# A change to a kernel

A Trainium2 kernel in raw Bass. Each change is traced through the code before it is run; then its result is given, and at the end why.

## The inputs

From the reference program:

~~~python
kernel_name = 'mk_decoder_preln_d1_seqx_r8_90e990'
~~~

The reference program's inputs, by name, type and shape:

~~~text
x: float32 [1, 1024, 128]
ctx_1024: float32 [1, 6404, 128]
L0_attn_down_w: float32 [128, 64]
L0_attn_down_b: float32 [64]
L0_attn_up_w: float32 [64, 128]
L0_attn_up_b: float32 [128]
L0_attn_norm1_w: float32 [64]
L0_attn_norm2_w: float32 [128]
L0_attn_qkv1_w: float32 [32, 96]
L0_attn_qkv1_b: float32 [96]
L0_attn_proj1_w: float32 [32, 32]
L0_attn_proj1_b: float32 [32]
L0_attn_rpb1: float32 [19, 8]
L0_attn_qkv2_w: float32 [32, 96]
L0_attn_qkv2_b: float32 [96]
L0_attn_proj2_w: float32 [32, 32]
L0_attn_proj2_b: float32 [32]
L0_attn_rpb2: float32 [39, 8]
L0_attn_ffn_w1: float32 [128, 256]
L0_attn_ffn_b1: float32 [256]
L0_attn_ffn_w2: float32 [256, 128]
L0_attn_ffn_b2: float32 [128]
L0_xattn_Wq: float32 [128, 128]
L0_ffn_router_w: float32 [128, 8]
L0_ffn_router_b: float32 [8]
L0_ffn_sw1: float32 [128, 256]
L0_ffn_sb1: float32 [256]
L0_ffn_sw2: float32 [256, 128]
L0_ffn_sb2: float32 [128]
L0_ffn_rw1: float32 [8, 128, 256]
L0_ffn_rb1: float32 [8, 256]
L0_ffn_rw2: float32 [8, 256, 128]
L0_ffn_rb2: float32 [8, 128]
~~~

## The kernel

This version passes the check below. Parts that the changes do not touch are left out, as marked.

~~~python
from contextlib import ExitStack
import concourse.bass as bass
from concourse import mybir
# ... lines 4 to 9 stand in the diff
P = 128
T = 1024
D = 128
NT = T // P
HALVES = 2
TH = NT // HALVES
CH = T // HALVES
DI = 64
C = DI // 2
HD = 4
HID = 256
# ... lines 21 to 26 stand in the diff
BRANCHES = (dict(w=10, groups=2, windows=(52, 51)), dict(w=20, groups=4, windows=(27, 25)))
for _b in BRANCHES:
# ... lines 29 to 38 left out
BIAS_COLS = BIAS_SEL + 2 * P
BIAS_LOW, BIAS_MASK, BIAS_ROWS = 32, 36, 37
# ... lines 41 to 51 left out
L_CAUSAL = L_FOLD + 96
L_ROUTER = L_CAUSAL + P
# ... lines 54 to 67 stand in the diff
        def sem(name):
            return stack.enter_context(nc.semaphore(name))
        ps = stack.enter_context(nc.psum_tensor("ps", [P, 8, 512], F32))
        x_sb = sb("x_sb", [P, NT, D])
        first_sb = sb("first_sb", [P, DI + P + P])
        down_sb, ident = first_sb[:, 0:DI + P], first_sb[:, DI + P:DI + 2 * P]
# ... lines 74 to 76 left out
        late_sb = sb("late_sb", [P, NL])
        fold_sb = late_sb[:, L_FOLD:L_CAUSAL]
        causal_sb = late_sb[:, L_CAUSAL:L_ROUTER]
# ... lines 80 to 86 stand in the diff
        upb_sb = sb("upb_sb", [DI, D])
        qkvw_sb = sb("qkvw_sb", [C + 1, QKV + P])
        moe_w1_sb = sb("moe_w1_sb", [P, EX, HID])
        moe_w2_sb = sb("moe_w2_sb", [P, EX, NC, D])
        moe_b2_sb = sb("moe_b2_sb", [EX, D])
# ... lines 92 to 102 left out
        xn = sb("xn", [P, NT, D])
        xs = sb("xs", [P, NT, D])
        xi = sb("xi", [P, NT, DI])
        xi2 = sb("xi2", [P, NT, DI])
# ... lines 107 to 110 left out
        qkv20 = [sb(f"qkv20_{h}", [P, BRANCHES[1]["w"], 32]) for h in range(2)]
        prod = [sb(f"prod{b['w']}", [P, HD + 1, n]) for b, n in zip(BRANCHES, elems)]
# ... lines 113 to 118 left out
        xcT = sb("xcT", [P, 1100])
# ... lines 120 to 130 left out
        xl = [sb(f"xl_{h}", [P, TH, D]) for h in range(2)]
# ... lines 132 to 141 left out
        mv3 = sb("mv3", [P, NT, 2])
        rstd4 = sb("rstd4", [P, NT])
        lg = [sb(f"lg_{h}", [P, TH, E]) for h in range(2)]
        lmx = [sb(f"lmx_{h}", [P, TH]) for h in range(2)]
        lsum = [sb(f"lsum_{h}", [P, TH]) for h in range(2)]
# ... lines 147 to 153 stand in the diff
        pr_cols = pr[:].rearrange("p a n -> p (a n)")
        ctx_sb = pr_cols[:, 0:T + D]
        ctxT_sb, wqT_sb, wqc = ctx_sb[:, 0:T], ctx_sb[:, T:T + D], pr_cols[:, T + D:T + 2 * D]
        winT = [hid[0:C + 1].rearrange("p a c n -> p (a c n)")[:, 0:HALVES * XCOLS],
                prT[0:C + 1].rearrange("p a n -> p (a n)")[:, 0:HALVES * XCOLS]]
# ... lines 159 to 177 left out
        ld_late = sem("ld_late")
        ld_w1 = sem("ld_w1")
        ld_moe = sem("ld_moe")
# ... lines 181 to 183 left out
        cleared = sem("cleared")
# ... lines 185 to 188 left out
        xf_high_ready = sem("xf_high_ready")
# ... lines 190 to 214 left out
        wv_ready = [sem("wv10_ready"), sem("wv20_ready")]
        va_ready = [sem("va10_ready"), sem("va20_ready")]
        wv_ps = [sem("wv10_ps"), sem("wv20_ps")]
# ... lines 218 to 226 left out
        xc_tok_ps = sem("xc_tok_ps")
        xp_ready = sem("xp_ready")
# ... lines 229 to 255 left out
        x2_ready = sem("x2_ready")
        stats3 = sem("stats3")
        rstd4_ready = sem("rstd4_ready")
        xf_ready = sem("xf_ready")
        xfT_ps = sem("xfT_ps")
        xfT_ready = sem("xfT_ready")
        lg_ps = sem("lg_ps")
        lg_ready = sem("lg_ready")
# ... lines 264 to 266 left out
        wT_ready = sem("wT_ready")
        b2_ps = sem("b2_ps")
        moe_h_ps = sem("moe_h_ps")
# ... lines 270 to 275 stand in the diff
        def qkv_part(b, h, c):
            if b == 0:
                return qkv10[h][:, c]
            nh = BRANCHES[1]["nh"]
            return qkv20[h][:, :, c * nh:(c + 1) * nh]
# ... lines 281 to 286 left out
        def window_out(b, h):
            return ps[:, 4 * h + 1 - b, 0:(HD + 1) * BRANCHES[b]["w"] * BRANCHES[b]["nh"]]
# ... lines 289 to 298 stand in the diff
        def output_cols(h, e, t):
            if (h, e) == LAST:
                return ps[:, 4 + t, 0:D]
            return ps[:, slot_bank(slot(h, e)), t * D:(t + 1) * D]
# ... lines 303 to 307 left out
        def pT_parts(t):
            if t < 4:
                return [("act" if t % 2 else "dve", 0, t + 1)]
            return [("dve", 0, 4), ("act", 4, t + 1)]
# ... lines 312 to 336 left out
        def _(sp):
            for n, part in enumerate(PARTS):
                cols = slice(part.start * P, part.stop * P)
                sp.dma_start(x_sb[:, part, :], x[:, part, :]).then_inc(ld_x[n], 16)
                sp.dma_start(xT_sb[:, cols], xT[:, cols]).then_inc(ld_xT[n], 16)
                if n == 0:
                    sp.dma_start(consts_sb[:], consts).then_inc(ld_vec, 16)
            sp.wait_ge(bias_clear, 1)
            sp.dma_start(bias_sb[0:BIAS_HIGH, :], bias[0:BIAS_HIGH, :]).then_inc(ld_bias, 16)
            sp.dma_start(bias_sb[BIAS_LOW:BIAS_ROWS, :], bias[BIAS_HIGH:, :]).then_inc(ld_bias, 16)
            sp.dma_start(ctx_sb, ctx).then_inc(ld_ctx, 16)
            sp.dma_start(moe_w1_sb[:], moe_w1).then_inc(ld_w1, 16)
# ... lines 349 to 358 stand in the diff
        def _(pool):
            steps = [0]
            def step(ins):
                steps[0] += 1
                ins.then_inc(pool_step, 1)
            def settle():
                pool.wait_ge(pool_step, steps[0])
            step(pool.memset(minus_half[:], -0.5))
            pool.memset(pu[0][:], 0.0).then_inc(cleared, 1)
            pool.memset(pu[1][:], 0.0).then_inc(cleared, 1)
# ... lines 369 to 382 left out
            def xn_tiles():
                pool.wait_ge(rstd0_ready, 2)
                for t in range(NT):
                    pool.tensor_scalar(xn[:, t, :], x_sb[:, t, :], mv[:, t, 0:1], rstd0[:, t:t + 1],
                                       ALU.subtract, ALU.mult).then_inc(xn_ready, 1)
# ... lines 388 to 391 left out
            def w1_low(a):
# ... lines 393 to 397 left out
                n = EX // W1_CUTS
                e = slice(a * n, (a + 1) * n)
                pool.tensor_tensor(w1_lo[:, e], moe_w1_sb[:, e], w1_hi[:, e].bitcast(F32),
                                   ALU.subtract).then_inc(w1_low_ready, 1)
            def clear():
                pool.memset(ox[1][:], 0.0).then_inc(cleared, 1)
                pool.memset(ox[0][:], 0.0).then_inc(cleared, 1)
                for h in range(HALVES):
                    pool.memset(wts[h][:], 1.0).then_inc(cleared, 1)
            def narrow():
                pool.wait_ge(ld_down, 16)
# ... lines 409 to 414 stand in the diff
            def xs_add(h):
                hs = slice(h * TH, (h + 1) * TH)
                pool.wait_ge(xp_ready, h + 1)
# ... lines 418 to 420 left out
                pool.tensor_tensor(xs[:, hs, :], xs[:, hs, :], xp[h][:], ALU.add).then_inc(xs_ready, 1)
# ... lines 422 to 430 left out
            rstd1_pow(1)
            xs_begin()
# ... lines 433 to 438 stand in the diff
            w1_low(0)
            w1_low(1)
# ... lines 441 to 443 left out
            rstd4_pow(2)
            rstd4_pow(3)
# ... lines 446 to 455 stand in the diff
            src = ps[0:C, 2 + 2 * b:4 + 2 * b, :].rearrange("p a n -> p (a n)")
            if h == 0:
# ... lines 458 to 460 left out
        def _(act):
# ... lines 462 to 465 left out
            def downc_copy():
                act.wait_ge(setup_ps, 1)
                act.activation(downc[:], ps[:, 7, 0:DI], ACT.Copy).then_inc(downc_ready, 1)
# ... lines 469 to 499 left out
            def pu_copy():
                act.wait_ge(setup_ps, 2)
                act.wait_ge(cleared, 2)
                for b in range(2):
                    for g in range(4):
                        r = slice(32 * g, 32 * g + 32)
                        act.activation(pu[b][r, g, :], ps[r, 0, 128 * b:128 + 128 * b], ACT.Copy).then_inc(pu_ready, 1)
                act.activation(out_bias[:], ps[:, 0, 256:257], ACT.Identity,
                               bias=cols_sb[:, V_UPB:V_UPB + 1]).then_inc(out_bias_ready, 1)
            def v_copy():
                act.wait_ge(v_ps, 1)
                act.activation(v_sb[:].rearrange("p (a t) d -> p a (t d)", a=2), ps[:, 6:8, :],
                               ACT.Copy).then_inc(v_ready, 1)
            def window_exp(b, h):
                act.wait_ge(sc_ready[b], h + 1)
                act.activation(sc[b], sc[b], ACT.Exp).then_inc(exp_ready[b], 1)
            def ox_copy(b, h):
                br = BRANCHES[b]
                w, n = br["w"], br["nh"] * HD
                act.wait_ge(vn_ready[b], h + 1)
                act.wait_ge(cleared, 4)
                if h:
                    act.wait_ge(ot_ps[b], h)
                for g in range(br["groups"]):
                    r = slice(g * br["slots"], (g + 1) * br["slots"])
                    act.activation(ox[b][r, 0:w, g * n:(g + 1) * n], vn[b][r].rearrange("p (i c) -> p i c", c=n),
                                   ACT.Copy).then_inc(ox_ready[b], 1)
            def ot_copy(b, h):
# ... lines 528 to 530 left out
                act.activation(ot[b][:], ps[:, bank(h, 1 - b), 0:ot[b].shape[1]], ACT.Copy).then_inc(ot_ready[b], 1)
            def xc20_copy(h):
# ... lines 533 to 536 left out
                for a in range(2):
# ... lines 538 to 540 left out
                    act.activation(dst[:, 2 * a:2 * a + 2], src, ACT.Identity,
                                   bias=out_bias[:, 0:1]).then_inc(xc20_ready, 1)
# ... lines 543 to 551 left out
            def ffn_gelu(h, c):
                act.wait_ge(ffn_h_ps, h * NC + c + 1)
                act.activation(ffn_hid[h][:, c, :], ps[:, bank(h, c), :], ACT.Gelu,
                               bias=cols_sb[:, V_B1 + c:V_B1 + c + 1]).then_inc(ffn_h_ready, 1)
# ... lines 556 to 558 left out
            def softmax(t):
                h = t // TH
                act.wait_ge(max_ready, t + 1)
                if t >= 2:
                    act.wait_ge(pT_ps, parts_before(t - 1))
                n = P * (t + 1)
                act.activation(pr[:, t % 2, 0:n], score_cols(t), ACT.Exp, bias=nmx[:, t:t + 1],
                               scale=rstd3[h][:, t % TH:t % TH + 1],
                               accum_out=den[:, t:t + 1]).then_inc(p_ready, 1)
            def pT_copy(t):
                for n, (engine, a, z) in enumerate(pT_parts(t)):
                    if engine == "act":
                        act.wait_ge(pT_ps, parts_before(t) + n + 1)
                        if t >= 2:
                            act.wait_ge(pv_ps, t - 1)
                        else:
                            act.wait_ge(qkv_ps[1], 2 * HALVES)
                        act.activation(prT[:, t % 2, a * P:z * P], ps[:, pT_bank(t, n), 0:(z - a) * P],
                                       ACT.Copy).then_inc(pT_act, 1)
            def xfT_copy(h, n):
# ... lines 579 to 581 left out
                act.activation(xfT[h][:, a * P:z * P], ps[:, at, k * P:(k + z - a) * P],
                               ACT.Copy).then_inc(xfT_ready, 1)
            def xf_high(h, n):
# ... lines 585 to 588 left out
                act.activation(xf_hi[h][:, a * P:z * P], ps[:, at, k * P:(k + z - a) * P],
                               ACT.Copy).then_inc(xf_high_ready, 1)
            def router_exp(h):
                act.wait_ge(lg_ready, h + 1)
# ... lines 593 to 601 stand in the diff
                else:
                    act.wait_ge(qkv_ps[0], HALVES)
                i = V_EB1 + e * NC + c
                act.activation(hid[:, k % DEEP, c, :], ps[:, c, :], ACT.Gelu,
                               bias=cols_sb[:, i:i + 1]).then_inc(moe_h_ready, 1)
# ... lines 607 to 651 left out
            xfT_copy(0, 1)
# ... lines 653 to 707 stand in the diff
        def _(dve):
            steps = [0]
            def step(ins):
                steps[0] += 1
                ins.then_inc(dve_step, 1)
            def settle():
                dve.wait_ge(dve_step, steps[0])
# ... lines 715 to 810 left out
            def window_values(b, h):
# ... lines 812 to 814 left out
                values = window_out(b, h).rearrange("p (d r) -> p d r", d=HD + 1)
# ... lines 816 to 865 left out
            def pT_copy(t):
                for n, (engine, a, z) in enumerate(pT_parts(t)):
                    if engine == "dve":
                        dve.wait_ge(pT_ps, parts_before(t) + n + 1)
                        if t >= 2:
                            dve.wait_ge(pv_ps, t - 1)
                        else:
                            dve.wait_ge(qkv_ps[1], 2 * HALVES)
                        dve.tensor_copy(prT[:, t % 2, a * P:z * P],
                                        ps[:, pT_bank(t, n), 0:(z - a) * P]).then_inc(pT_dve, 1)
# ... lines 876 to 883 left out
            def x2_moments(t):
                h = t // TH
                dve.wait_ge(x2_ready, t + 1)
                step(dve.bn_stats(st2[h][:, t % TH, :], x2[h][:, t % TH, :]))
                settle()
                dve.bn_aggr(mv3[:, t, :], st2[h][:, t % TH, :]).then_inc(stats3, 1)
# ... lines 890 to 909 left out
            def router(h):
                dve.wait_ge(lexp_ready, h + 1)
                step(dve.tensor_reduce(lsum[h][:], lg[h][:], AX.X, ALU.add))
                settle()
                step(dve.reciprocal(lmx[h][:], lsum[h][:]))
                settle()
                step(dve.tensor_tensor(lg[h][:], lg[h][:], spread(lmx[h][:], 2, E), ALU.mult))
                settle()
                for op, dst in ((ALU.is_gt, gt[h]), (ALU.is_equal, eq[h])):
                    step(dve.tensor_tensor(dst[:].rearrange("p t (e f) -> p t e f", e=E), spread(lg[h][:], 2, E),
                                           spread(lg[h][:], 3, E), op))
                settle()
                step(dve.tensor_tensor(eq[h][:], eq[h][:], spread(tri_sb, 1, TH), ALU.mult))
                settle()
                step(dve.tensor_tensor(gt[h][:], gt[h][:], eq[h][:], ALU.add))
# ... lines 925 to 940 stand in the diff
                                  ALU.add).then_inc(moe_taken, TH)
            def moe_add(h, e):
                n = slot(h, e)
                if e == 1:
# ... lines 945 to 951 stand in the diff
                        dve.wait_ge(last_ps, t + 1)
                    dve.scalar_tensor_tensor(acc[:, g, :], output_cols(h, e, t), wts[h][:, t, e:e + 1],
                                             acc[:, g, :], ALU.mult, ALU.add).then_inc(moe_taken, 1)
# ... lines 955 to 1040 left out
            xf_low(0, 1)
            x1_moments(1)
# ... lines 1043 to 1067 stand in the diff
            x2_moments(7)
# ... lines 1069 to 1089 stand in the diff
        def _(pe):
            def mm(dst, lhs, rhs, start=True, stop=True):
                return pe.matmul(dst, lhs, rhs, start=start, stop=stop)
            def idle_columns(n):
                pe.wait_ge(cleared, 1)
                zeros = pu[0][:].rearrange("p i d -> p (i d)")
                for _ in range(n):
                    mm(ps[:, 6, :], zeros[:, 0:P], zeros)
            def centre():
                pe.wait_ge(ld_down, 16)
                mm(ps[:, 7, 0:DI], down_sb[:, DI:DI + P], down_sb[:, 0:DI]).then_inc(setup_ps, 1)
# ... lines 1101 to 1282 left out
            def columns_copied(t, n):
                before = [e for u in range(t) for e, _, _ in pT_parts(u)] + [e for e, _, _ in pT_parts(t)[:n]]
                if before.count("act"):
                    pe.wait_ge(pT_act, before.count("act"))
                if before.count("dve"):
                    pe.wait_ge(pT_dve, before.count("dve"))
# ... lines 1289 to 1298 left out
            def values(t):
                columns_copied(t, len(pT_parts(t)))
                if t == 0:
                    pe.wait_ge(v_ready, 1)
                if t % TH:
                    pe.wait_ge(x2_ready, t)
                for k in range(t + 1):
                    last = mm(value_cols(t), prT[:, t % 2, k * P:(k + 1) * P], v_sb[:, k, :],
                              start=(k == 0), stop=(k == t))
                last.then_inc(pv_ps, 1)
            def xf_columns(t):
                pe.wait_ge(xf_ready, t + 1)
# ... lines 1311 to 1317 left out
                pe.transpose(ps[:, at, n * P:(n + 1) * P], xl[t // TH][:, t % TH, :], ident).then_inc(xfT_ps, 1)
            def router_logits(h):
                pe.wait_ge(xfT_ready, 2 * (h + 1))
                pe.wait_ge(ld_late, 16)
# ... lines 1322 to 1331 stand in the diff
            def expert_bias(h):
# ... lines 1333 to 1343 stand in the diff
                if k == 0:
                    pe.wait_ge(w1_low_ready, W1_CUTS)
                    pe.wait_ge(p_ready, TH)
                else:
                    pe.wait_ge(moe_h_ready, NC * (k - 1) + c + 1)
                cols = slice(c * P, (c + 1) * P)
                mm(ps[:, c, :], w1_hi[:, e, cols], xf_hi[h][:], stop=False)
                mm(ps[:, c, :], w1_lo[:, e, cols], xf_hi[h][:], start=False, stop=False)
                if e == 0:
# ... lines 1353 to 1372 stand in the diff
                                  moe_w2_sb[:, e, c, :], start=(c == 0), stop=(c == NC - 1))
                    if (h, e) == LAST:
                        last.then_inc(last_ps, 1)
                    elif t == TH - 1:
                        last.then_inc(moe_ps, 1)
# ... lines 1378 to 1454 left out
            xf_columns(3)
            ffn_output(1)
# ... lines 1457 to 1542 stand in the diff
    import numpy as np
    import concourse.bacc as bacc
    from concourse.bass_utils import run_bass_kernel_spmd
    a = {n: np.asarray(v) for n, v in inputs.items()}
    f = np.float32
    def attn(name):
        return a["L0_attn_" + name]
    def moe(name):
        return a["L0_ffn_" + name]
# ... lines 1552 to 1554 left out
    bias = np.zeros((BIAS_ROWS, BIAS_COLS), f)
# ... lines 1556 to 1576 left out
    slot = np.arange(P)
# ... lines 1578 to 1581 left out
    arrays = {
# ... lines 1583 to 1586 left out
        "consts": np.concatenate([np.tile(rows, (P, 1)), cols], 1),
        "proj_up": np.stack([np.stack([np.tile(attn(f"proj{n}_w").T, (1, 4)) for n in (1, 2)], 1),
                             attn("up_w").reshape(2, C, D).transpose(1, 0, 2)], 1),
        "up_w": attn("up_w"),
        "qkv_w": np.concatenate([grouped(1, 2), np.pad(grouped(2, 4).reshape(C + 1, 4, 24), ((0, 0), (0, 0), (0, 8)))
# ... lines 1592 to 1606 stand in the diff
~~~

## The check

Each version is built for the chip and then run in the instruction-level simulator with its race detector on. The run must end, and the outputs must be finite and agree with the reference within bounds. A version can fail by a data race, a semaphore race, a deadlock, NaN or inf, wrong values, a read of memory that it has not written, or a refusal by the build. The simulator fills memory that was never written with NaN and refuses most reads of bytes that still belong to an earlier tile.

## Change 1, to the kernel above

~~~diff
--- before.py
+++ after.py
@@ -4,6 +4,8 @@
 F32 = mybir.dt.float32
 F32R = mybir.dt.float32r
 BF16 = mybir.dt.bfloat16
+I32 = mybir.dt.int32
+U32 = mybir.dt.uint32
 ALU = mybir.AluOpType
 ACT = mybir.ActivationFunctionType
 AX = mybir.AxisListType
@@ -21,6 +23,11 @@
 NC = HID // P
 E = 8
 EX = E + 1
+TOP = 2
+ST = TOP * 4 + E - 1
+SG = 4
+TW = HID + NC * D + NC
+RING = 4
 QKV = 3 * C
 DEEP = 3
 MASKED = -(2.0 ** 100)
@@ -54,14 +61,16 @@
 L_TRI = L_ROUTER + E
 L_FFN1 = L_TRI + E * E
 L_FFN2 = L_FFN1 + HID
-NL = L_FFN2 + HID
+L_TILES = L_FFN2 + HID
+L_STEPS = L_TILES + ST
+NL = L_STEPS + 4
 def spread(ap, axis, n):
     ap = ap.unsqueeze(axis)
     shape = list(ap.shape)
     shape[axis] = n
     return ap.broadcast_to(shape)
 def decoder_layer(nc, x, xT, ctx, first, consts, proj_up, up_w, qkv_w, bias, late, moe_w1, moe_w2,
-                  moe_b2, out):
+                  moe_b2, moe_tile, rows_dram, mix_dram, out):
     with ExitStack() as stack:
         def sb(name, shape, dt=F32):
             return stack.enter_context(nc.sbuf_tensor(name, shape, dt))
@@ -80,7 +89,9 @@
         router_sb = late_sb[:, L_ROUTER:L_TRI]
         tri_sb = late_sb[:, L_TRI:L_FFN1]
         ffn_w1_sb = late_sb[:, L_FFN1:L_FFN2]
-        ffn_w2_sb = late_sb[:, L_FFN2:NL].rearrange("p (c n) -> p c n", c=NC)
+        ffn_w2_sb = late_sb[:, L_FFN2:L_TILES].rearrange("p (c n) -> p c n", c=NC)
+        tiles_sb = late_sb[:, L_TILES:L_STEPS]
+        steps_sb = late_sb[:, L_STEPS:NL]
         proj_up_sb = sb("proj_up_sb", [C, 2, 2, D])
         projT_sb = proj_up_sb[:, 0]
         up_sb = proj_up_sb[:, 1]
@@ -147,7 +158,33 @@
         gt = [sb(f"gt_{h}", [P, TH, E * E]) for h in range(2)]
         eq = [sb(f"eq_{h}", [P, TH, E * E]) for h in range(2)]
         wts = [sb(f"wts_{h}", [P, TH, EX]) for h in range(2)]
-        wT = [sb(f"wT_{h}", [EX, CH]) for h in range(2)]
+        wT = [sb("wT", [EX, CH])] * 2
+        chosen16 = sb("chosen16", [P, TH + 1, E], BF16)
+        tri16 = sb("tri16", [P, P], BF16)
+        ones16 = sb("ones16", [P, P], BF16)
+        picks = sb("picks", [P, TOP, TH, E])
+        picked = xi[:].rearrange("p t d -> p (t d)")[:, 0:TOP * TH * E].rearrange("p (k t e) -> p k t e", k=TOP, t=TH)
+        gates = sb("gates", [P, TOP, TH])
+        spare = xi2[:].rearrange("p t d -> p (t d)")
+        over = spare[:, 0:4 * E].rearrange("p (e n) -> p e n", n=4)
+        size = sb("size", [P, E])
+        sizes = spare[:, 4 * E:4 * E + E * E].rearrange("p (e f) -> p e f", f=E)
+        begin = sb("begin", [P, E])
+        end = sb("end", [P, E])
+        place = sb("place", [P, TH, E])
+        place_f = sb("place_f", [P, TOP, TH])
+        place_u = sb("place_u", [P, TOP, TH], U32)
+        past = spare[:, 128:128 + ST * E].rearrange("p (j e) -> p j e", e=E)
+        tile_f = sb("tile_f", [P, ST])
+        tile_i = sb("tile_i", [P, ST], I32)
+        free20 = prod[1][:].rearrange("p d n -> p (d n)")
+        xg = free20[:, 0:ST * D].rearrange("p (j d) -> p j d", d=D)
+        xgT = free20[:, ST * D:2 * ST * D]
+        hid_s = xn[:].rearrange("p t d -> p (t d)")[:, 0:3 * NC * P].rearrange("p (a c n) -> p a c n", a=3, c=NC)
+        free10 = prod[0][:].rearrange("p d n -> p (d n)")
+        mixed = free10[:, 0:TOP * TH * D].rearrange("p (k t d) -> p k t d", k=TOP, d=D)
+        tile_w = [qkv20[0][:].rearrange("p i n -> p (i n)")[:, 0:TW], qkv20[1][:].rearrange("p i n -> p (i n)")[:, 0:TW],
+                  xcT[:, 0:TW], xcT[:, TW:2 * TW]]
         acc = sb("acc", [P, NT, D])
         x2 = [acc[:, h * TH:(h + 1) * TH, :] for h in range(2)]
         xT_sb = acc[:].rearrange("p t d -> p (t d)")
@@ -270,6 +307,24 @@
         moe_h_ready = sem("moe_h_ready")
         moe_ps = sem("moe_ps")
         last_ps = sem("last_ps")
+        tri_ready = sem("tri_ready")
+        chosen_ready = sem("chosen_ready")
+        counts_ps = sem("counts_ps")
+        counts_taken = sem("counts_taken")
+        place_ready = sem("place_ready")
+        tiles_ready = sem("tiles_ready")
+        scattered = sem("scattered")
+        ld_sorted = [sem(f"ld_sorted_{g}") for g in range(-(-ST // SG))]
+        ld_tile = [sem(f"ld_tile_{n}") for n in range(RING)]
+        sorted_ps = sem("sorted_ps")
+        sorted_ready = sem("sorted_ready")
+        tile_h_ps = sem("tile_h_ps")
+        tile_h_ready = sem("tile_h_ready")
+        tile_ps = sem("tile_ps")
+        tile_ready = sem("tile_ready")
+        mix_stored = sem("mix_stored")
+        mix_back = sem("mix_back")
+        mix_done = sem("mix_done")
         moe_taken = sem("moe_taken")
         block = stack.enter_context(nc.Block())
         XI_BANK = (1, 3)
@@ -289,10 +344,16 @@
         def qk_parts(h):
             return HD if h == 0 else 2
         W1_CUTS = 3
-        SLOTS = EX + 1
         BIAS_SLOT = 3
         def slot(h, e):
-            return h * SLOTS + e + (e >= BIAS_SLOT)
+            return 0 if h == 0 else 2 + e + (e >= BIAS_SLOT)
+        def bias_slot(h):
+            return 1 if h == 0 else 2 + BIAS_SLOT
+        def dense(h, e):
+            return h + e
+        GROUPS = [(a, min(a + SG, ST)) for a in range(0, ST, SG)]
+        def sorted_bank(g):
+            return 2 + g % 2
         def slot_bank(n):
             return 2 + n % 2
         LAST = (HALVES - 1, EX - 1)
@@ -349,10 +410,43 @@
             sp.dma_start(late_sb[:], late).then_inc(ld_late, 16)
             sp.dma_start(moe_w2_sb[:], moe_w2).then_inc(ld_moe, 16)
             sp.dma_start(moe_b2_sb[:], moe_b2).then_inc(ld_moe, 16)
+            def load_tile(j):
+                sp.wait_ge(tiles_ready, 1)
+                if j < RING:
+                    sp.wait_ge(wv_ready[1], HD * HALVES)
+                    sp.wait_ge(xc_tok_ps, HALVES)
+                else:
+                    sp.wait_ge(tile_ps, j - RING + 1)
+                e = sp.value_load(tile_i[0:1, j:j + 1], min_val=0, max_val=E - 1)
+                sp.dma_start(tile_w[j % RING], moe_tile[bass.ds(e, 1)].rearrange("a p n -> (a p) n"))\
+                  .then_inc(ld_tile[j % RING], 16)
+            rows_v = rows_dram.rearrange("(j p) d -> p j d", p=P)
+            mix_v = mix_dram.rearrange("(j p) d -> p j d", p=P)
+            def load_sorted():
+                sp.wait_ge(scattered, 16 * TOP * TH)
+                sp.wait_ge(wv_ps[1], HALVES)
+                for g, (a, z) in enumerate(GROUPS):
+                    sp.dma_start(xg[:, a:z, :], rows_v[:, a:z, :]).then_inc(ld_sorted[g], 16)
+            def store_mix(g):
+                a, z = GROUPS[g]
+                sp.wait_ge(tile_ready, z)
+                sp.dma_start(mix_v[:, a:z, :], xg[:, a:z, :]).then_inc(mix_stored, 16)
+            load_tile(0)
+            load_tile(1)
+            load_tile(2)
+            load_tile(3)
+            load_sorted()
+            for g in range(len(GROUPS)):
+                for j in range(RING + g * SG, min(RING + (g + 1) * SG, ST)):
+                    load_tile(j)
+                store_mix(g)
             out_v = out.rearrange("o (t p) d -> (o p) t d", p=P)
             for h in range(HALVES):
                 for t in range(TH):
-                    sp.wait_ge(moe_taken, slot(h, EX - 1) * TH + t + 1)
+                    if h == 0:
+                        sp.wait_ge(mix_done, t + 1)
+                    else:
+                        sp.wait_ge(moe_taken, slot(h, EX - 1) * TH + t + 1)
                     sp.dma_start(out_v[:, h * TH + t, :], acc[:, h * TH + t, :]).then_inc(stored, 16)
             sp.wait_ge(stored, 16 * NT)
         @block.gpsimd
@@ -409,6 +503,25 @@
                 pool.tensor_copy(ident16[:], ident).then_inc(casts, 1)
                 pool.wait_ge(ld_late, 16)
                 pool.tensor_copy(causal16[:], causal_sb).then_inc(casts, 1)
+            def sort_consts():
+                pool.memset(ones16[:], 1.0).then_inc(tri_ready, 1)
+                pool.memset(chosen16[:, TH, :], 0.0).then_inc(tri_ready, 1)
+                pool.wait_ge(ld_late, 16)
+                pool.tensor_scalar(tri16[:], causal_sb, 0.0, None, ALU.is_lt).then_inc(tri_ready, 1)
+            def scatter(t):
+                pool.wait_ge(place_ready, 1)
+                pool.wait_ge(xf_ready, t + 1)
+                for k in range(TOP):
+                    pool.indirect_dma_start(rows_dram, bass.IndirectOffsetOnAxis(ap=place_u[:, k, t:t + 1], axis=0),
+                                            xl[0][:, t, :], None).then_inc(scattered, 16)
+            def gather():
+                pool.wait_ge(mix_stored, 16 * len(GROUPS))
+                pool.wait_ge(wv_ps[0], HALVES)
+                for k in range(TOP):
+                    for t in range(TH):
+                        pool.indirect_dma_start(mixed[:, k, t, :], None, mix_dram,
+                                                bass.IndirectOffsetOnAxis(ap=place_u[:, k, t:t + 1], axis=0))\
+                            .then_inc(mix_back, 16)
             def rstd2_pow(h):
                 pool.wait_ge(ss2_ready, TH * (h + 1))
                 rstd(rstd2[h][:], ss2[h][:], 1.0 / D, 1e-6, rstd2_ready)
@@ -433,6 +546,7 @@
             xn_tiles()
             clear()
             narrow()
+            sort_consts()
             rstd2_pow(0)
             xs_add(0)
             rstd3_pow(0)
@@ -446,10 +560,15 @@
             w1_low(2)
             xs_add(1)
             rstd3_pow(1)
+            scatter(0)
+            scatter(1)
             rstd4_pow(4)
+            scatter(2)
             rstd4_pow(5)
+            scatter(3)
             rstd4_pow(6)
             rstd4_pow(7)
+            gather()
         def window_part(b, h):
             a, z = BRANCHES[b]["first"]
             cut = BRANCHES[b]["windows"][0] * BRANCHES[b]["w"] - a
@@ -593,9 +712,25 @@
                 act.activation(lg[h][:], lg[h][:], ACT.Exp).then_inc(lexp_ready, 1)
             def wT_copy(h):
                 act.wait_ge(wT_ps, h + 1)
-                act.activation(wT[h][:], ps[0:EX, slot_bank(h * SLOTS + BIAS_SLOT), :], ACT.Copy).then_inc(wT_ready, 1)
+                if h:
+                    act.wait_ge(b2_ps, h)
+                act.activation(wT[h][:], ps[0:EX, slot_bank(bias_slot(h)), :], ACT.Copy).then_inc(wT_ready, 1)
+            def sorted_copy(g):
+                a, z = GROUPS[g]
+                act.wait_ge(sorted_ps, g + 1)
+                act.wait_ge(wv_ps[1], HALVES)
+                act.activation(xgT[:, a * P:z * P], ps[:, sorted_bank(g), 0:(z - a) * P],
+                               ACT.Copy).then_inc(sorted_ready, 1)
+            def tile_gelu(j):
+                act.wait_ge(tile_h_ps, j + 1)
+                act.wait_ge(xp_ready, HALVES)
+                if j >= 3:
+                    act.wait_ge(tile_ps, j - 2)
+                for c in range(NC):
+                    act.activation(hid_s[:, j % 3, c, :], ps[:, 4 + j % 2, c * P:(c + 1) * P], ACT.Gelu,
+                                   bias=tile_w[j % RING][:, HID + NC * D + c:HID + NC * D + c + 1]).then_inc(tile_h_ready, 1)
             def moe_gelu(h, e, c):
-                k = h * EX + e
+                k = dense(h, e)
                 act.wait_ge(moe_h_ps, k * NC + c + 1)
                 if k >= DEEP:
                     act.wait_ge(moe_ps, k - DEEP + 1)
@@ -653,55 +788,58 @@
             xf_high(0, 1)
             moe_gelu(0, 0, 0)
             moe_gelu(0, 0, 1)
-            moe_gelu(0, 1, 0)
+            router_exp(0)
             x1T_copy(1)
-            moe_gelu(0, 1, 1)
-            moe_gelu(0, 2, 0)
-            router_exp(0)
             softmax(4)
             softmax(5)
             pT_copy(4)
-            moe_gelu(0, 2, 1)
-            moe_gelu(0, 3, 0)
-            moe_gelu(0, 3, 1)
-            moe_gelu(0, 4, 0)
+            softmax(6)
             pT_copy(5)
-            softmax(6)
+            softmax(7)
             wT_copy(0)
             pT_copy(6)
-            softmax(7)
-            moe_gelu(0, 4, 1)
-            moe_gelu(0, 5, 0)
             pT_copy(7)
-            moe_gelu(0, 5, 1)
-            moe_gelu(0, 6, 0)
-            moe_gelu(0, 6, 1)
-            moe_gelu(0, 7, 0)
-            moe_gelu(0, 7, 1)
             xfT_copy(1, 0)
             xfT_copy(1, 1)
             xf_high(1, 0)
             xf_high(1, 1)
-            moe_gelu(0, 8, 0)
-            moe_gelu(0, 8, 1)
+            sorted_copy(0)
+            sorted_copy(1)
+            router_exp(1)
+            sorted_copy(2)
+            sorted_copy(3)
             moe_gelu(1, 0, 0)
             moe_gelu(1, 0, 1)
             moe_gelu(1, 1, 0)
+            tile_gelu(0)
             moe_gelu(1, 1, 1)
-            router_exp(1)
+            tile_gelu(1)
+            tile_gelu(2)
             moe_gelu(1, 2, 0)
+            tile_gelu(3)
             moe_gelu(1, 2, 1)
+            tile_gelu(4)
             moe_gelu(1, 3, 0)
+            tile_gelu(5)
             moe_gelu(1, 3, 1)
+            tile_gelu(6)
+            wT_copy(1)
             moe_gelu(1, 4, 0)
+            tile_gelu(7)
             moe_gelu(1, 4, 1)
-            wT_copy(1)
+            tile_gelu(8)
             moe_gelu(1, 5, 0)
+            tile_gelu(9)
             moe_gelu(1, 5, 1)
+            tile_gelu(10)
             moe_gelu(1, 6, 0)
+            tile_gelu(11)
             moe_gelu(1, 6, 1)
+            tile_gelu(12)
             moe_gelu(1, 7, 0)
+            tile_gelu(13)
             moe_gelu(1, 7, 1)
+            tile_gelu(14)
             moe_gelu(1, 8, 0)
             moe_gelu(1, 8, 1)
         @block.vector
@@ -925,16 +1063,68 @@
                 settle()
                 step(dve.tensor_reduce(eq[h][:, :, 0:E], gt[h][:].rearrange("p t (e f) -> p t e f", e=E), AX.X, ALU.add))
                 settle()
+                if h == 0:
+                    dve.wait_ge(tri_ready, 2)
+                    dve.tensor_scalar(chosen16[:, 0:TH, :], eq[h][:, :, 0:E], float(TOP), None,
+                                      ALU.is_lt).then_inc(chosen_ready, 1)
                 dve.scalar_tensor_tensor(wts[h][:, :, 1:EX], eq[h][:, :, 0:E], 2.0, lg[h][:], ALU.is_lt, ALU.mult)\
                    .then_inc(wts_ready, 1)
+            def token_picks():
+                for k in range(TOP):
+                    step(dve.tensor_scalar(picks[:, k], eq[0][:, :, 0:E], float(k), None, ALU.is_equal))
+                settle()
+                step(dve.tensor_tensor(picked, picks[:], spread(lg[0][:], 1, TOP), ALU.mult))
+                settle()
+                step(dve.tensor_reduce(gates[:], picked, AX.X, ALU.add))
+            def token_places():
+                dve.wait_ge(counts_ps, 1)
+                counts = ps[:, 3, 0:(TH + 1) * E].rearrange("p (t e) -> p t e", e=E)
+                step(dve.tensor_tensor(over, spread(counts[:, TH, :], 2, 4), spread(steps_sb, 1, E), ALU.is_gt))
+                settle()
+                step(dve.tensor_reduce(size[:], over, AX.X, ALU.add))
+                settle()
+                step(dve.tensor_tensor(sizes, tri_sb.rearrange("p (e f) -> p e f", e=E), spread(size[:], 1, E), ALU.mult))
+                settle()
+                step(dve.tensor_reduce(begin[:], sizes, AX.X, ALU.add))
+                settle()
+                dve.scalar_tensor_tensor(place[:], spread(begin[:], 1, TH), float(P), counts[:, 0:TH, :], ALU.mult,
+                                         ALU.add).then_inc(counts_taken, 1)
+                dve.wait_ge(counts_taken, 1)
+                step(dve.tensor_tensor(picked, picks[:], spread(place[:], 1, TOP), ALU.mult))
+                settle()
+                step(dve.tensor_reduce(place_f[:], picked, AX.X, ALU.add))
+                settle()
+                dve.tensor_copy(place_u[:], place_f[:]).then_inc(place_ready, 1)
+            def tile_experts():
+                step(dve.tensor_tensor(end[:], begin[:], size[:], ALU.add))
+                settle()
+                step(dve.tensor_tensor(past, spread(end[:], 1, ST), spread(tiles_sb, 2, E), ALU.is_le))
+                settle()
+                step(dve.tensor_reduce(tile_f[:], past, AX.X, ALU.add))
+                settle()
+                dve.tensor_scalar(tile_i[:], tile_f[:], float(E - 1), None, ALU.min).then_inc(tiles_ready, 1)
+            def tile_copy(j):
+                dve.wait_ge(tile_ps, j + 1)
+                dve.wait_ge(sorted_ps, j // SG + 1)
+                dve.tensor_copy(xg[:, j, :], ps[:, 6 + j % 2, 0:D]).then_inc(tile_ready, 1)
+            def mix():
+                dve.wait_ge(mix_back, 16 * TOP * TH)
+                dve.wait_ge(moe_taken, 2 * TH)
+                for t in range(TH):
+                    step(dve.scalar_tensor_tensor(acc[:, t, :], mixed[:, 0, t, :], gates[:, 0, t:t + 1], acc[:, t, :],
+                                                  ALU.mult, ALU.add))
+                settle()
+                for t in range(TH):
+                    dve.scalar_tensor_tensor(acc[:, t, :], mixed[:, 1, t, :], gates[:, 1, t:t + 1], acc[:, t, :],
+                                             ALU.mult, ALU.add).then_inc(mix_done, 1)
             def shared_add(h):
                 dve.wait_ge(xf_ready, TH * (h + 1))
                 dve.wait_ge(x2_ready, TH * (h + 1))
-                dve.wait_ge(moe_ps, h * EX + 1)
+                dve.wait_ge(moe_ps, dense(h, 0) + 1)
                 dve.tensor_tensor(x2[h], ps[:, slot_bank(slot(h, 0)), :].rearrange("p (t d) -> p t d", t=TH), x2[h],
                                   ALU.add).then_inc(moe_taken, TH)
             def bias_add(h):
-                n = h * SLOTS + BIAS_SLOT
+                n = bias_slot(h)
                 dve.wait_ge(b2_ps, h + 1)
                 dve.wait_ge(moe_taken, n * TH)
                 dve.tensor_tensor(x2[h], ps[:, slot_bank(n), :].rearrange("p (t d) -> p t d", t=TH), x2[h],
@@ -945,7 +1135,7 @@
                     dve.wait_ge(wts_ready, h + 1)
                 dve.wait_ge(moe_taken, n * TH)
                 if (h, e) != LAST:
-                    dve.wait_ge(moe_ps, h * EX + e + 1)
+                    dve.wait_ge(moe_ps, dense(h, e) + 1)
                 for t in range(TH):
                     g = h * TH + t
                     if (h, e) == LAST:
@@ -1043,25 +1233,25 @@
             router_logits(0)
             row_max(4)
             row_max(5)
+            router(0)
             pT_copy(4)
-            shared_add(0)
+            token_picks()
             pT_copy(5)
             x2_tile(4)
+            token_places()
             row_max(6)
-            router(0)
+            shared_add(0)
             x2_moments(4)
-            moe_add(0, 1)
+            tile_experts()
             x2_tile(5)
-            moe_add(0, 2)
+            x2_moments(5)
             pT_copy(6)
             row_max(7)
-            bias_add(0)
-            pT_copy(7)
             x2_norm(4)
             x2_tile(6)
-            x2_moments(5)
-            moe_add(0, 3)
             x2_moments(6)
+            pT_copy(7)
+            bias_add(0)
             x2_norm(5)
             x2_norm(6)
             x2_tile(7)
@@ -1069,21 +1259,32 @@
             x2_norm(7)
             xf_low(1, 0)
             xf_low(1, 1)
-            moe_add(0, 4)
             router_logits(1)
-            moe_add(0, 5)
-            moe_add(0, 6)
-            moe_add(0, 7)
-            moe_add(0, 8)
+            tile_copy(0)
+            shared_add(1)
             router(1)
-            shared_add(1)
+            tile_copy(1)
+            tile_copy(2)
             moe_add(1, 1)
+            tile_copy(3)
+            tile_copy(4)
             moe_add(1, 2)
+            tile_copy(5)
+            tile_copy(6)
             bias_add(1)
             moe_add(1, 3)
+            tile_copy(7)
+            tile_copy(8)
             moe_add(1, 4)
+            tile_copy(9)
+            tile_copy(10)
             moe_add(1, 5)
+            tile_copy(11)
+            tile_copy(12)
             moe_add(1, 6)
+            tile_copy(13)
+            tile_copy(14)
+            mix()
             moe_add(1, 7)
             moe_add(1, 8)
         @block.tensor
@@ -1322,10 +1523,58 @@
                 for t in range(TH):
                     last = mm(ps[:, bank(h, 3), t * E:(t + 1) * E], xfT[h][:, t * P:(t + 1) * P], router_sb)
                 last.then_inc(lg_ps, 1)
+            def token_counts():
+                pe.wait_ge(chosen_ready, 1)
+                pe.wait_ge(tri_ready, 3)
+                counts = ps[:, 3, 0:(TH + 1) * E]
+                mm(counts, tri16[:], chosen16[:].rearrange("p t e -> p (t e)"), stop=False)
+                for u in range(TH):
+                    last = mm(counts[:, (u + 1) * E:].rearrange("p (t e) -> p t e", e=E), ones16[:],
+                              spread(chosen16[:, u, :], 1, TH - u), start=False, stop=(u == TH - 1))
+                last.then_inc(counts_ps, 1)
+            def sorted_columns(g):
+                a, z = GROUPS[g]
+                pe.wait_ge(ld_sorted[g], 16)
+                if g < 2:
+                    pe.wait_ge(moe_taken, (g + 1) * TH)
+                else:
+                    pe.wait_ge(sorted_ready, g - 1)
+                for j in range(a, z):
+                    last = pe.transpose(ps[:, sorted_bank(g), (j - a) * P:(j - a + 1) * P], xg[:, j, :], ident)
+                last.then_inc(sorted_ps, 1)
+            def tile_hidden(j):
+                pe.wait_ge(sorted_ready, j // SG + 1)
+                pe.wait_ge(ld_tile[j % RING], 16 * (j // RING + 1))
+                if j == 0:
+                    pe.wait_ge(xfT_ready, 2 * HALVES)
+                    pe.wait_ge(xf_high_ready, 2 * HALVES)
+                elif j == 1:
+                    columns_copied(NT - 1, len(pT_parts(NT - 1)))
+                else:
+                    pe.wait_ge(tile_h_ready, NC * (j - 1))
+                w1 = tile_w[j % RING]
+                for c in range(NC):
+                    last = mm(ps[:, 4 + j % 2, c * P:(c + 1) * P], w1[:, c * P:(c + 1) * P], xgT[:, j * P:(j + 1) * P])
+                last.then_inc(tile_h_ps, 1)
+            def tile_output(j):
+                pe.wait_ge(tile_h_ready, NC * (j + 1))
+                if j == 1:
+                    pe.wait_ge(lg_ready, HALVES)
+                    pe.wait_ge(x2_ready, NT)
+                elif j >= 2:
+                    pe.wait_ge(tile_ready, j - 1)
+                for c in range(NC):
+                    last = mm(ps[:, 6 + j % 2, 0:D], hid_s[:, j % 3, c, :],
+                              tile_w[j % RING][:, HID + c * D:HID + (c + 1) * D],
+                              start=(c == 0), stop=(c == NC - 1))
+                last.then_inc(tile_ps, 1)
             def weight_rows(h):
-                n = h * SLOTS + BIAS_SLOT
+                n = bias_slot(h)
                 pe.wait_ge(wts_ready, h + 1)
-                pe.wait_ge(moe_taken, (n - 1) * TH)
+                if h == 0:
+                    pe.wait_ge(counts_taken, 1)
+                else:
+                    pe.wait_ge(moe_taken, (n - 1) * TH)
                 for t in range(TH):
                     last = pe.transpose(ps[0:EX, slot_bank(n), t * P:(t + 1) * P], wts[h][:, t, :], ident)
                 last.then_inc(wT_ps, 1)
@@ -1333,11 +1582,11 @@
                 pe.wait_ge(wT_ready, h + 1)
                 pe.wait_ge(ld_moe, 32)
                 for t in range(TH):
-                    last = mm(ps[:, slot_bank(h * SLOTS + BIAS_SLOT), t * D:(t + 1) * D], wT[h][:, t * P:(t + 1) * P],
+                    last = mm(ps[:, slot_bank(bias_slot(h)), t * D:(t + 1) * D], wT[h][:, t * P:(t + 1) * P],
                               moe_b2_sb[:])
                 last.then_inc(b2_ps, 1)
             def hidden(h, e, c):
-                k = h * EX + e
+                k = dense(h, e)
                 if e == 0:
                     pe.wait_ge(xf_high_ready, 2 * (h + 1))
                     pe.wait_ge(xfT_ready, 2 * (h + 1))
@@ -1353,20 +1602,21 @@
                     pe.wait_ge(xf_low_ready, 2 * (h + 1))
                 mm(ps[:, c, :], w1_hi[:, e, cols], xf_lo[h][:], start=False).then_inc(moe_h_ps, 1)
             def output(h, e):
-                k, n = h * EX + e, slot(h, e)
+                k, n = dense(h, e), slot(h, e)
                 pe.wait_ge(moe_h_ready, NC * (k + 1))
                 if n == 0:
                     pe.wait_ge(xfT_ready, 2)
                     pe.wait_ge(ld_moe, 32)
-                elif n == 1:
-                    pe.wait_ge(lg_ready, 1)
                 elif (h, e) == LAST:
                     pe.wait_ge(x2_ready, NT)
                     pe.wait_ge(wts_ready, HALVES)
                     pe.wait_ge(xfT_ready, 2 * HALVES)
                     pe.wait_ge(xf_high_ready, 2 * HALVES)
+                    pe.wait_ge(tile_h_ready, NC * ST)
+                    pe.wait_ge(tile_ready, ST)
                 else:
                     pe.wait_ge(moe_taken, TH * (n - 1))
+                    pe.wait_ge(sorted_ready, len(GROUPS))
                 for t in range(TH):
                     for c in range(NC):
                         last = mm(output_cols(h, e, t), hid[:, k % DEEP, c, t * P:(t + 1) * P],
@@ -1457,86 +1707,97 @@
             hidden(0, 0, 0)
             router_logits(0)
             hidden(0, 0, 1)
-            hidden(0, 1, 0)
             x1_columns(1)
-            hidden(0, 1, 1)
-            hidden(0, 2, 0)
             scores(4, 0)
             scores(4, 1)
             output(0, 0)
             scores(5, 0)
             scores(5, 1)
             p_columns(4, 0)
-            output(0, 1)
             p_columns(4, 1)
-            hidden(0, 2, 1)
+            token_counts()
             values(4)
-            hidden(0, 3, 0)
             p_columns(5, 0)
             scores(6, 0)
             scores(6, 1)
             p_columns(5, 1)
-            hidden(0, 3, 1)
-            hidden(0, 4, 0)
-            output(0, 2)
             values(5)
-            hidden(0, 4, 1)
-            hidden(0, 5, 0)
+            weight_rows(0)
             p_columns(6, 0)
-            weight_rows(0)
             scores(7, 0)
             scores(7, 1)
             p_columns(6, 1)
             expert_bias(0)
-            output(0, 3)
+            values(6)
             p_columns(7, 0)
-            values(6)
             p_columns(7, 1)
-            hidden(0, 5, 1)
-            hidden(0, 6, 0)
             values(7)
-            hidden(0, 6, 1)
-            output(0, 4)
-            hidden(0, 7, 0)
             xf_columns(4)
-            hidden(0, 7, 1)
             xf_columns(5)
             xf_columns(6)
             xf_columns(7)
-            output(0, 5)
-            hidden(0, 8, 0)
+            sorted_columns(0)
+            sorted_columns(1)
             router_logits(1)
-            hidden(0, 8, 1)
             hidden(1, 0, 0)
-            output(0, 6)
             hidden(1, 0, 1)
-            output(0, 7)
+            sorted_columns(2)
+            sorted_columns(3)
             hidden(1, 1, 0)
+            tile_hidden(0)
             hidden(1, 1, 1)
-            output(0, 8)
+            tile_hidden(1)
+            tile_hidden(2)
+            tile_output(0)
             output(1, 0)
             hidden(1, 2, 0)
+            tile_hidden(3)
+            tile_output(1)
             hidden(1, 2, 1)
+            tile_hidden(4)
+            tile_output(2)
             output(1, 1)
             hidden(1, 3, 0)
+            tile_hidden(5)
+            tile_output(3)
             hidden(1, 3, 1)
+            tile_hidden(6)
+            tile_output(4)
             output(1, 2)
+            weight_rows(1)
             hidden(1, 4, 0)
+            tile_hidden(7)
+            tile_output(5)
             hidden(1, 4, 1)
-            weight_rows(1)
+            tile_hidden(8)
+            tile_output(6)
+            expert_bias(1)
+            output(1, 3)
             hidden(1, 5, 0)
-            output(1, 3)
+            tile_hidden(9)
+            tile_output(7)
             hidden(1, 5, 1)
-            expert_bias(1)
+            tile_hidden(10)
+            tile_output(8)
+            output(1, 4)
             hidden(1, 6, 0)
+            tile_hidden(11)
+            tile_output(9)
             hidden(1, 6, 1)
-            output(1, 4)
+            tile_hidden(12)
+            tile_output(10)
+            output(1, 5)
             hidden(1, 7, 0)
-            output(1, 5)
+            tile_hidden(13)
+            tile_output(11)
             hidden(1, 7, 1)
+            tile_hidden(14)
+            tile_output(12)
+            output(1, 6)
             hidden(1, 8, 0)
-            output(1, 6)
+            tile_output(13)
             hidden(1, 8, 1)
+            tile_output(14)
             output(1, 7)
             output(1, 8)
 def kernel(**inputs):
@@ -1592,15 +1853,20 @@
                                  .reshape(C + 1, P)], 1),
         "bias": np.concatenate([bias[0:BIAS_HIGH], bias[BIAS_LOW:]], 0),
         "late": np.concatenate([fold, causal, moe("router_w"), tri, attn("ffn_w1"),
-                                attn("ffn_w2").reshape(NC, P, D).transpose(1, 0, 2).reshape(P, -1)], 1),
+                                attn("ffn_w2").reshape(NC, P, D).transpose(1, 0, 2).reshape(P, -1),
+                                np.tile(np.arange(ST, dtype=f), (P, 1)), np.tile(np.arange(4, dtype=f) * P, (P, 1))], 1),
         "moe_w1": np.concatenate([moe("sw1")[None], moe("rw1")], 0).transpose(1, 0, 2),
         "moe_w2": w2.reshape(EX, NC, P, D).transpose(2, 0, 1, 3),
+        "moe_tile": np.concatenate([moe("rw1"), moe("rw2").reshape(E, NC, P, D).transpose(0, 2, 1, 3).reshape(E, P, -1),
+                                    moe("rb1").reshape(E, NC, P).transpose(0, 2, 1)], 2),
         "moe_b2": np.concatenate([moe("sb2")[None], moe("rb2")], 0),
     }
     arrays = {n: np.ascontiguousarray(v) for n, v in arrays.items()}
     nc = bacc.Bacc("TRN2", target_bir_lowering=False, num_devices=1)
     args = {n: nc.dram_tensor("in_" + n, v.shape, F32, kind="ExternalInput").ap() for n, v in arrays.items()}
     out = nc.dram_tensor("out", (1, T, D), F32, kind="ExternalOutput").ap()
-    decoder_layer(nc, out=out, **args)
+    rows_dram = nc.dram_tensor("rows_dram", (ST * P, D), F32, kind="Internal").ap()
+    mix_dram = nc.dram_tensor("mix_dram", (ST * P, D), F32, kind="Internal").ap()
+    decoder_layer(nc, rows_dram=rows_dram, mix_dram=mix_dram, out=out, **args)
     r = run_bass_kernel_spmd(nc, [{"in_" + n: v for n, v in arrays.items()}], core_ids=[0])
     return r.results[0]["out"]
~~~

### Trace

**Step 1. Hunks in order.**
- Constants: `TOP=2`, `ST = 2*4+8-1 = 15`, `SG=4`, `TW = 256+256+2 = 514`, `RING=4`; I32 and U32 added.
- `late` grows by 15 + 4 columns (`tiles_sb`, `steps_sb`).
- SBUF: `wT` becomes one buffer; sort buffers are added; views alias `xi`, `xi2`, `prod`, `xn`, `qkv20`, `xcT`.
- New semaphores; `slot` and `bias_slot` renumber the uses of banks 2 and 3, `dense` the hidden and output counts.
- SP: dynamic weight loads, `load_sorted`, `store_mix`, changed output waits.
- Pool: `sort_consts`, `scatter`, `gather`.
- ACT: `sorted_copy`, `tile_gelu`, changed `wT_copy`; half 0's routed gelus removed.
- DVE: picks, places, tile experts, tile copies, mix.
- PE: counts, sorted transposes, tile matmuls (banks 4 to 7); half 0's routed matmuls removed.
- Host: `moe_tile`, plus `rows_dram` and `mix_dram` of kind `Internal`, 15*128 = 1920 rows each.

**Step 2. Are the renumbered counts consistent?** `shared_add(0)` takes `moe_taken` to 4 and `bias_add(0)` to 8. `shared_add(1)` (slot 2) waits `moe_ps >= 2` and reaches 12. `moe_add(1,1)` (slot 3) waits 12, reaches 16; slot 4 reaches 20; `bias_add(1)` (slot 5) reaches 24; `moe_add(1,3)` waits 24. The last slot is 2+8+1 = 11, so the store waits 44+t+1. `dense(1,e) = 1+e` matches one output in half 0. The counts agree.

**Step 3. Banks 2 and 3.** `token_counts` writes bank 3 after `chosen_ready`, which follows the half 0 logits. `weight_rows(0)` rewrites it after `counts_taken`, whose increment is on the last read of `counts`; the first read was settled before. `sorted_columns(0)` waits `moe_taken >= 4`, group 1 waits 8, groups 2 and 3 wait `sorted_ready` 1 and 2. `output(1,0)` waits `sorted_ready >= 4`. These overlaps are closed by waits.

**Step 4. Sort arithmetic.** `tri16` is one where causal is negative, so partition p contributes to column m when p < m: an exclusive prefix, given the usual mask orientation (its construction is left out). For u=0 the second matmul covers t=1..4, for u=3 only t=4, which is the total column. `over` counts n in 0..3 with count > 128n, the ceiling for counts up to 512. `begin` uses the tie-break triangle as sum over lower experts. Tiles total at most 8+7 = 15. `tile_i` is clamped to 7. `over` takes only one tensor from PSUM, as the Trainium skill demands of VectorE. Positions are in range.

**Step 5. The tile ring.** `load_tile(4)` waits `tile_ps >= 1`, so tile 0's matmuls are over and, before them, its gelus. Load 14 waits 11. `tile_hidden(j)` waits 16*(j//4+1) on its own ring semaphore, and two loads in flight never share one. `hid_s` slot j%3 is rewritten after `tile_ps >= j-2`. Banks 4+j%2 are reused after `tile_h_ready >= 2*(j-1)`, banks 6+j%2 after `tile_ready >= j-1`. Widths fit: 640 >= 514 and 1100 >= 1028. Earlier users of banks 4 to 7 lie partly in omitted lines; the printed waits on `xfT_ready`, `lg_ready`, `x2_ready` and the pT copies are aimed at them, and that part cannot be settled further.

**Step 6. Can the queues lock?** PE `tile_output(5)` needs `tile_copy(3)`, behind DVE `moe_add(1,1)`, whose `output(1,1)` is earlier on PE. `tile_output(7)` needs copy 5, behind `moe_add(1,2)`, with `output(1,2)` earlier. `tile_output(9)` needs copy 7, behind `bias_add(1)` and `moe_add(1,3)`; both PE producers come after `tile_output(6)` and before `tile_hidden(9)`. `mix()` waits for the gather, which needs four stores, the last on `tile_ready >= 15`, and `tile_copy(14)` stands before `mix()`. SP's trip g=3 has an empty range(16,15), so only its store runs. Early on, `scatter(0)` needs `place_ready`, while `rstd4_pow(4)` behind it needs `x2_moments(4)`, after `token_places` on DVE. No cycle appears.

**Step 7. Shared DMA semaphores.** `scattered` is awaited at 16*2*4 = 128, its full total; `mix_stored` at 64; `mix_back` at 128. Each is the sum of all DMAs on it, so a partial completion cannot satisfy the wait, the hazard the Trainium skill's DMA page describes. `wT` shared by both halves: `wT_copy(1)` waits `b2_ps >= 1`, after `expert_bias(0)` read it. Both close.

**Step 8. Who writes every row of `rows_dram` before `load_sorted` reads it?** The only writer is
`pool.indirect_dma_start(rows_dram, ... place_u[:, k, t:t + 1] ...)`.
It runs for t=0..3 and k=0..1, 128 rows each: 8*128 = 1024 rows, all distinct. The reader is
`sp.dma_start(xg[:, a:z, :], rows_v[:, a:z, :])`
over groups (0,4), (4,8), (8,12), (12,15): all 1920 rows. At least 896 rows are never written. They are each expert's padding up to a multiple of 128, and all tiles past the last used one. No memset, initial DMA or input fills them: the tensor is declared `kind="Internal"`. No printed line selects used rows in `xg` either. Under the check's stated rule those rows arrive as NaN.

**Step 9. Does the NaN stay harmless?** The gather picks only `place_u` rows of `mix_dram`, so padding rows would be dropped if nothing mixed rows. However, `pe.transpose(..., xg[:, j, :], ident)` comes first; the Trainium skill describes a PE transpose as data against identity, out = in.T @ identity. Computed as products, NaN*0 is NaN and a padded tile loses its valid rows too. If it moves data only, the NaN columns still enter `sorted_copy`, `xgT`, `tile_hidden` and `tile_gelu`, whose inputs are then non-finite on every run, since 896 rows are always missing. Which treatment applies is not stated, but NaN is present on the way in both.

**Step 10. Remaining places.** `mix_dram` is stored whole before the gather, so it has no hole of its own. `chosen16[:, TH]` is cleared before `tri_ready` reaches 2, and its other columns are written before `chosen_ready`. `mixed` spans 1024 columns, all filled by eight gathers. `acc[:, t]` is updated in `mix` after `moe_taken >= 8`, past `bias_add(0)`.

**Step 11. Weighing.** Semaphore counts, bank hand-overs, queue order and the sort arithmetic trace through. The one certain fault is the unfilled part of `rows_dram`, read on every schedule and for any routing. It would first show as NaN in the sorted tiles; a refusal as a never-written read is the nearest alternative. A pass would require the internal DRAM tensor to start finite, or NaN in padding rows to be tolerated. The forecast is NaN.

Verdict before the run: it produces NaN or inf (chance of passing: 24 in 100).

### Result

The version produced NaN or inf.

~~~text
NonfiniteError: rows_dram has 34688 nan elements, 52.9296875%
~~~

## Trying a fix

Step 8 found this: `rows_dram` has unscattered padding rows. The message's 34688 elements are 271 rows of 128, and 52.9296875% makes the read 65536 elements: one four-tile `load_sorted` group, 512 rows. One repair is to write every row before `scatter` places the real ones.

~~~diff
--- before.py
+++ after.py
@@ -71,5 +71,5 @@
     return ap.broadcast_to(shape)
 def decoder_layer(nc, x, xT, ctx, first, consts, proj_up, up_w, qkv_w, bias, late, moe_w1, moe_w2,
-                  moe_b2, moe_tile, rows_dram, mix_dram, out):
+                  moe_b2, moe_tile, zero_rows, rows_dram, mix_dram, out):
     with ExitStack() as stack:
         def sb(name, shape, dt=F32):
@@ -314,4 +314,5 @@
         place_ready = sem("place_ready")
         tiles_ready = sem("tiles_ready")
+        rows_cleared = sem("rows_cleared")
         scattered = sem("scattered")
         ld_sorted = [sem(f"ld_sorted_{g}") for g in range(-(-ST // SG))]
@@ -411,4 +412,6 @@
             sp.dma_start(moe_w2_sb[:], moe_w2).then_inc(ld_moe, 16)
             sp.dma_start(moe_b2_sb[:], moe_b2).then_inc(ld_moe, 16)
+            sp.dma_start(rows_dram.rearrange("(j p) d -> p j d", p=P),
+                         zero_rows.rearrange("(j p) d -> p j d", p=P)).then_inc(rows_cleared, 16)
             def load_tile(j):
                 sp.wait_ge(tiles_ready, 1)
@@ -510,4 +513,5 @@
                 pool.tensor_scalar(tri16[:], causal_sb, 0.0, None, ALU.is_lt).then_inc(tri_ready, 1)
             def scatter(t):
+                pool.wait_ge(rows_cleared, 16)
                 pool.wait_ge(place_ready, 1)
                 pool.wait_ge(xf_ready, t + 1)
@@ -1861,4 +1865,5 @@
                                     moe("rb1").reshape(E, NC, P).transpose(0, 2, 1)], 2),
         "moe_b2": np.concatenate([moe("sb2")[None], moe("rb2")], 0),
+        "zero_rows": np.zeros((ST * P, D), f),
     }
     arrays = {n: np.ascontiguousarray(v) for n, v in arrays.items()}
~~~

All 1920 rows become zero before the first scatter, and `load_sorted` still follows all eight scatters, so both writers are ordered before the read. Padding then yields finite tile outputs that `gather` does not pick. No SBUF is added, only one semaphore and one input. The fill has its own full count of 16 and precedes every wait on `tiles_ready`. The remaining risk is a later fault hidden by the early NaN, such as an alias or bank hand-over resting on omitted lines. Chance of passing: 77 in 100.

The patched version passed the check.

The pass confirms that rows left unwritten in `rows_dram` were the fault and that no second one was hidden for the inputs checked; the patched version was not run on a chip. The patch cures it: padding holds zeros, and the wait on `rows_cleared` is needed to keep the fill from overwriting scattered rows. The price is one more input and a DMA over all 1920 rows. A zeroed SBUF tile could be the source instead.

## Why change 1 failed

The deciding rule is the check's own: memory never written holds NaN, and an `Internal` DRAM tensor is no exception. Before the change half 0's routed experts ran on every token from SBUF, so no padding existed.

On a chip (not run) finite leftovers would be harmless by the code: each token keeps its own column, then row, through the tile matmuls, and `gather` fetches only `place_u` rows. Leftover NaN or inf bits would meet `pe.transpose` against `ident`.

The trace in hindsight. Step 8 decided it. Its "At least 896 rows" is exact, since the scattered rows are distinct. Step 11's "It would first show as NaN in the sorted tiles" places it one stage late: the message names `rows_dram`, the source of the load. The result also settles step 11's alternative of a refused read, since NaN was reported. Step 9's open question, how the transpose treats NaN, is not settled: the run stopped earlier, and in the patched version the padding is zero. Recounted and sound: store wait 44+t+1, load 14 waiting 11, `scattered` 128. Step 4's mask orientation and step 5's earlier users of banks 4 to 7 rested on left-out lines. The pass of the patched version bears out the bank hand-overs for the inputs checked. The sort alone does not show the orientation, since the opposite strict triangle would also give each token of an expert its own place.

To carry over. When a change scatters rows into an internal DRAM buffer padded to tile multiples and loads the buffer back whole, count rows written against rows read, and look for an ordered fill of the padding before the scatter.
